# A change to a kernel

A Trainium2 kernel in raw Bass. Each change is traced through the code before it is run; then its result is given, and at the end why.

## The inputs

From the reference program:

~~~python
kernel_name = 'mk_audio_tower_d2_tok_audfeat256_r4_0ecc2e'
~~~

The reference program's inputs, by name, type and shape:

~~~text
x: float32 [8, 4, 750]
L0_tok_conv_w: float32 [9, 4, 4, 3]
L0_tok_conv_b: float32 [9, 4]
L0_tok_bn_gamma: float32 [9, 4]
L0_tok_bn_beta: float32 [9, 4]
L0_tok_bn_mean: float32 [9, 4]
L0_tok_bn_var: float32 [9, 4]
L0_tok_out_w: float32 [64, 4, 1]
L0_tok_out_b: float32 [64]
L0_attn_Q: float32 [8, 32, 64]
L0_attn_K: float32 [8, 32, 64]
L0_attn_VO: float32 [8, 64, 64]
L0_ffn_gate_w: float32 [64, 8]
L0_ffn_gate_b: float32 [8]
L0_ffn_w1: float32 [8, 64, 256]
L0_ffn_b1: float32 [8, 256]
L0_ffn_w2: float32 [8, 256, 64]
L0_ffn_b2: float32 [8, 64]
L1_attn_pos_phases: float32 [4096, 32]
L1_attn_window_deltas: float32 [5]
L1_attn_mc_w: float32 [64, 64]
L1_attn_mc_b: float32 [64]
L1_attn_hop_w1: float32 [96, 64]
L1_attn_hop_b1: float32 [64]
L1_attn_hop_w2: float32 [64, 132]
L1_attn_hop_b2: float32 [132]
L1_attn_cpe_w: float32 [64, 32]
L1_attn_cpe_b: float32 [32]
L1_attn_ve_w: float32 [64, 64]
L1_attn_ve_b: float32 [64]
L1_attn_kce_w: float32 [64, 64]
L1_attn_kce_b: float32 [64]
L1_attn_ksk_w1: float32 [128, 64]
L1_attn_ksk_b1: float32 [64]
L1_attn_ksk_w2: float32 [64, 32]
L1_attn_ksk_b2: float32 [32]
L1_attn_sg_w1: float32 [64, 32]
L1_attn_sg_b1: float32 [32]
L1_attn_sg_w2: float32 [32, 1]
L1_attn_sg_b2: float32 [1]
L1_attn_ln_g: float32 [64]
L1_attn_ln_b: float32 [64]
L1_attn_out_w: float32 [64, 64]
L1_attn_out_b: float32 [64]
L1_ffn_router_w1: float32 [64, 32]
L1_ffn_router_b1: float32 [32]
L1_ffn_router_w2: float32 [32, 6]
L1_ffn_router_b2: float32 [6]
L1_ffn_expert_w1: float32 [6, 64, 64]
L1_ffn_expert_b1: float32 [6, 64]
L1_ffn_expert_w2: float32 [6, 64, 64]
L1_ffn_expert_b2: float32 [6, 64]
L1_ffn_expert_w3: float32 [6, 64, 64]
L1_ffn_expert_b3: float32 [6, 64]
~~~

## The kernel

This version passes the check below. Parts that the changes do not touch are left out, as marked.

~~~python
from contextlib import ExitStack
import concourse.bass as bass
import numpy as np
from concourse import mybir
F32 = mybir.dt.float32
BF16 = mybir.dt.bfloat16
U32 = mybir.dt.uint32
ALU = mybir.AluOpType
ACT = mybir.ActivationFunctionType
AX = mybir.AxisListType.X
B, CIN, L, D = 8, 4, 750, 64
NP, NJ, R = 4, 6, 125
NT, NG = NP * NJ, NP * NJ * 2
HALF = L // 2
# ... lines 15 to 35 left out
NBIAS = 861
def build(nc, t, out):
    with ExitStack() as ctx:
# ... lines 39 to 41 left out
        psum = ctx.enter_context(nc.psum_tensor("psum", [128, 8, 512], F32))
        bank = [psum[:, i, :] for i in range(8)]
# ... lines 44 to 56 left out
        bias = sb("bias", [128, NBIAS])
# ... lines 58 to 60 left out
        big = sb("big", [128, 2])
        WCOLS = [("gw", 16), ("hop1", 128), ("hop2", 264), ("wta", 320), ("ksk1", 128), ("ksm", 128), ("sg1", 64), ("ksk2", 64), ("sg2", 2), ("outw", 128),
                 ("rw1", 64), ("rw2", 12), ("b1", 16), ("b2", 4), ("e1b", 3), ("e2b", 3), ("kb", 1), ("sgb1", 1),
                 ("hopb", 1), ("rb1", 1), ("lng", 1), ("lnb", 1)]
        wall = sb("wall", [128, sum(n for _, n in WCOLS)])
        W, at = {}, 0
# ... lines 67 to 75 left out
        ASIZE = 37660
        arena = sb("arena", [128, ASIZE])
        def view(at, shape, dt=F32, parts=128):
            n = int(np.prod(shape))
            w = n if dt != BF16 else (n + 1) // 2
            assert at + w <= ASIZE, (at, shape)
            v = arena[0:parts, at:at + w]
            if dt != F32:
                v = v.bitcast(dt)
            if len(shape) > 1:
                dims = [f"d{i}" for i in range(len(shape))]
                v = v.rearrange(f"p ({' '.join(dims)}) -> p {' '.join(dims)}", **dict(zip(dims[1:], shape[1:])))
            return v, at + w
        Fw, at = view(0, [NB * KT, 160], parts=96)
        Wout1, at = view(at, [NS * B, D], parts=97)
        Wout = Wout1[0:96]
        P4, at = view(at, [256], parts=4)
        W96, at = view(at, [256], parts=96)
        xc1, at = view(at, [SEG], parts=97)
        xc = xc1[0:96]
        xs, at = view(at, [SEG], parts=96)
        xr, at = view(at, [SEG], parts=96)
        bmask, at = view(at, [B], parts=96)
        m24, at = view(at, [NS * B], parts=96)
        R4, at = view(at, [96], parts=4)
        bn, at = view(at, [3, NB], parts=96)
        ppt, at = view(at, [NJ * R], parts=PP)
        phases, at = view(at, [NJ * PP + WN], parts=R)
        ppx, at = view(at, [NJ, PP], parts=R)
        qload, at = view(at, [2, 2, 192])
        voload, at = view(at, [2, 4, D])
        early = [("hop1b", 128), ("kskb", 128), ("kcet", 128), ("kce", 64), ("kb1", 1), ("kceb", 1)]
        wearly, at = view(at, [sum(n for _, n in early)])
# ... lines 109 to 115 left out
        assert at <= ASIZE - 3 * 768
        PPF = sb("PPF", [128, L])
        QH, at = view(0, [B, 2, L])
        KH, at = view(at, [B, 2, L])
        CT, at = view(at, [2, 4, L])
        PR, at = view(at, [4, 2, 2 * THIRD], parts=R)
        NS_, at = view(at, [3, THIRD], BF16)
        MX, at = view(at, [2, 2, 4], parts=R)
        M1, at = view(at, [2, 4], parts=R)
        MR, at = view(at, [2, 4], parts=R)
        NM, at = view(at, [2, 64], BF16, parts=R)
        MT, at = view(at, [2, 126], BF16, parts=12)
        RD, at = view(at, [2, 4], parts=R)
        OT, at = view(at, [8, D], parts=R)
        OC, at = view(at, [2, 8, D + 1], parts=R)
        RC, at = view(at, [2, 8], parts=R)
        OR, at = view(at, [D], parts=R)
        XSQ, at = view(at, [NJ, D], parts=R)
        lnb, at = view(at, [4, NJ], parts=R)
        LG, at = view(at, [NJ, E0], parts=R)
        LD, at = view(at, [NJ, E0], parts=R)
        EQ, at = view(at, [NJ, E0], parts=R)
        OH, at = view(at, [NJ, E0], parts=R)
        SO, at = view(at, [NJ + 1, E0], parts=R)
        PX, at = view(at, [NJ, E0], parts=R)
        r1, at = view(at, [9, NJ], parts=R)
        w1p, at = view(0, [4, F0])
        w2e, at = view(at, [E0, 2, D])
        XB, at = view(at, [4, 8, 128])
        XBT, at = view(at, [4, 2 * CH])
        HM, at = view(at, [2, 2, 2, 2 * CH])
        YT, at = view(at, [4, 2 * CH])
        msk = SQ[:, 0, :]
        mski = msk.bitcast(U32)
        assert at <= ASIZE - 3 * 768
        HG, at = view(0, [2 * L])
        KG, at = view(at, [2 * L])
        SG, at = view(at, [2 * L])
        CX, at = view(at, [2 * L])
        CV1 = at + NJ * 256
        CV, at = view(at, [3 * NJ, 2, 2, D], parts=R)
        TC1 = at + 2 * NJ * 128
        CS0 = at
        TC, at = view(at, [6 * NJ, PH, PP], parts=R)
        TK1 = at + NJ * 128
        TK, at = view(at, [3 * NJ, 2, 2, PP], parts=R)
        SC1 = at + 2 * NJ * 128
        SC, at = view(at, [6 * NJ, PH, PP], parts=R)
        SK1 = at + NJ * 128
        SK, at = view(at, [3 * NJ, 2, 2, PP], parts=R)
        both = 6 * NJ * PH * PP + 3 * NJ * 4 * PP
        CS = arena[0:R, CS0:CS0 + 2 * both].rearrange("r (i n p) -> r i n p", i=2, p=PP)
        KS = arena[0:R, CS0 + 6 * NJ * PH * PP:CS0 + 6 * NJ * PH * PP + 2 * both]\
# ... lines 169 to 171 left out
        QF, at = view(at, [8, 2 * R])
        PT, at = view(at, [4, 4, PH, PP], parts=R)
        UV, at = view(at, [2, 4, PP], parts=R)
        UT, at = view(at, [4, 4, PP], parts=R)
        SM, at = view(at, [4, 2, 2, R], parts=R)
        ST, at = view(at, [2, NJ, 2, D])
        WS, at = view(at, [NG * PH], parts=R)
        WA, at = view(at, [4, NG * PH], parts=R)
        WE, at = view(at, [2 * NJ * PH, WN], parts=R)
        WX, at = view(at, [2 * NJ * PH, WN], parts=R)
        GA, at = view(at, [6, NG], parts=R)
        hdl, at = view(at, [WN], parts=R)
        WG, at = view(at, [NJ, 10], parts=R)
        pos1, at = view(at, [L])
        assert at <= ASIZE - 3 * 768, at
# ... lines 187 to 193 stand in the diff
        SEL, at = view(at, [3, 2, D])
        ramp, at = view(at, [6])
        b3r, at = view(at, [2, D])
        GP, at = view(at, [2, 2 * NJ, D], parts=R)
        RH, at = view(at, [2, L])
        GL, at = view(at, [2 * NJ, E1], parts=R)
        GE, at = view(at, [2 * NJ, E1], parts=R)
        GO, at = view(at, [2 * NJ, E1], parts=R)
        GC, at = view(at, [2 * NJ, E1], parts=R)
        GW, at = view(at, [2 * NJ, E1], parts=R)
# ... lines 204 to 209 stand in the diff
                S[n] = ctx.enter_context(nc.semaphore(n))
        sem(*[f"bank_full{i}" for i in range(8)], *[f"bank_free{i}" for i in range(8)])
        sem(*[f"{what}{k}" for k in range(4) for what in ("centred", "squared", "variance", "normed")])
        sem("dve_chain", "act_chain", "pool_chain", "rstd0")
        sem("zeroed", "dma_conv", "dma_weights", "consts", "w96", "conv_w", "bn_var", "bn_rstd",
            "conv_x", "vo_ready", "xbuf_zero",
            "ppt", "ppf", "trig_r", "trig_done")
# ... lines 217 to 223 stand in the diff
            "route1", "route1_ex", "route1_pad", "select", "shift_rows", "out_bias", "out_scaled", "stored")
        gathered = [S["gathered0"], S["gathered1"], S["gathered2"], S["gathered3"]]
        full = [S[f"bank_full{i}"] for i in range(8)]
        free = [S[f"bank_free{i}"] for i in range(8)]
        jobs = {}
        def take(pe, name):
            k = len(jobs)
            jobs[name] = k
            if k >= 8:
                pe.wait_ge(free[k % 8], k // 8)
            return bank[k % 8], full[k % 8]
        def filled(eng, name):
            k = jobs[name]
            eng.wait_ge(full[k % 8], k // 8 + 1)
            return bank[k % 8], free[k % 8]
        def emptied(eng, name):
            k = jobs[name]
            eng.wait_ge(free[k % 8], k // 8 + 1)
        def pairs(buf, p):
            return buf[:, p].rearrange("r j a d -> r (j a) d")
        def held(p):
            return slice(NJ * (p % 3), NJ * (p % 3) + NJ)
        def held2(p):
            return slice(2 * NJ * (p % 3), 2 * NJ * (p % 3) + 2 * NJ)
# ... lines 248 to 265 left out
        steps1 = [(p, th, ep) for p in range(NP) for th in range(2) for ep in range(3)]
# ... lines 267 to 270 left out
        todo = [("step", k) for k in range(len(steps1) + 3)]
# ... lines 272 to 275 left out
        for x in range(NT + 16):
# ... lines 277 to 302 left out
            for _ in range(PER if x >= FIRST else 0):
                k = todo[0][1]
                if x > gate_at[steps1[min(k, len(steps1) - 1)][0]] + 3:
# ... lines 306 to 375 left out
        before = [("proj", 0, 0, qk, th, a) for th in range(2) for qk in range(2) for a in range(2)]
# ... lines 377 to 379 left out
        after = [("out", b, j, h) for j in range(4, NJ) for h in range(2)]
# ... lines 381 to 451 left out
        def _(pe):
# ... lines 453 to 529 left out
            def ring(job):
# ... lines 531 to 584 left out
                elif kind == "pos":
                    b = job[1]
                    pe.wait_ge(S["onehot"], b + 1)
# ... lines 588 to 680 left out
            pe.wait_ge(S["w_late"], 16 * 3)
# ... lines 682 to 705 left out
            def expert_back(e):
                emptied(pe, ("y", e, 0))
                emptied(pe, ("y", e, 1))
                for h in range(2):
                    ps, done = take(pe, ("yb", e, h))
# ... lines 711 to 722 left out
            def hidden(p):
                for h in range(2):
                    emptied(pe, ("xt", 1, p, h))
                for th in range(2):
                    cols = slice(p * L + th * HALF, p * L + (th + 1) * HALF)
                    own = slice(p % 2 * L + th * HALF, p % 2 * L + (th + 1) * HALF)
                    for name, w in (("hop", W["hop1"]), ("sg", W["sg1"])):
                        ps, done = take(pe, (name, p, th))
                        pe.matmul(ps[0:w.shape[1], 0:HALF], w, XT[:, cols], start=True, stop=True).then_inc(done, 1)
                    if th == 0:
                        pe.wait_ge(S["cx"], p + 1)
                    ps, done = take(pe, ("ksk", p, th))
                    pe.matmul(ps[:, 0:HALF], W["ksk1"], XT[:, cols], start=True, stop=False)
                    pe.matmul(ps[:, 0:HALF], W["ksm"], CX[:, own], start=False, stop=True).then_inc(done, 1)
            def tokens(p, h):
                if h == 0:
                    for th in range(2):
                        emptied(pe, ("ksk", p, th))
                    pe.wait_ge(S["hop_act"], 2 * (p + 1))
                for i in range(NJ * p + 3 * h, NJ * p + 3 * h + 3):
                    cols = slice(i * R, (i + 1) * R)
                    own = slice((i - p // 2 * 2 * NJ) * R, (i - p // 2 * 2 * NJ + 1) * R)
                    ps, done = take(pe, ("tok", i))
                    pe.matmul(ps[0:R, 0:320], XT[:, cols], W["wta"], start=True, stop=True)
                    pe.matmul(ps[0:R, 320:384], KG[:, own], W["ksk2"], start=True, stop=True).then_inc(done, 1)
                    ps, done = take(pe, ("ao", i))
# ... lines 749 to 751 left out
            def gate_sums(p):
                pe.wait_ge(S["gate"], p + 1)
                for name, m in (("gcum", triu), ("gtot", ones)):
                    ps, done = take(pe, (name, p))
                    pe.matmul(ps[0:R, 0:2 * NJ], m[0:R, 0:R], GA[:, 0, 2 * NJ * p:2 * NJ * (p + 1)],
                              start=True, stop=True).then_inc(done, 1)
            def features(x):
# ... lines 759 to 762 left out
                for a in range(2):
                    ps, done = take(pe, ("qf", x, a))
                    pe.transpose(ps[:, 0:R], QQ[:, g + a, :], ident[0:R, 0:R])
                    pe.transpose(ps[:, R:2 * R], FF[:, g + a, :], ident[0:R, 0:R]).then_inc(done, 1)
            def masked(x):
                p, j = divmod(x, NJ)
                g = 2 * NJ * (p % 3) + 2 * j
                for k in range(2):
                    ps, done = take(pe, ("sm", x, k))
                    for a in range(2):
                        if k == 0:
                            emptied(pe, ("qf", x, a))
# ... lines 775 to 777 left out
                if j < NJ - 1:
                    ps, done = take(pe, ("state", x))
# ... lines 780 to 784 left out
            def retrieved(x):
                p, j = divmod(x, NJ)
                g = 2 * NJ * (p % 3) + 2 * j
                emptied(pe, ("sm", x, 0))
                emptied(pe, ("sm", x, 1))
                if j:
                    pe.wait_ge(S["state"], p * (NJ - 1) + j)
                ps, done = take(pe, ("ret", x))
# ... lines 793 to 800 left out
            def product(p):
                pe.wait_ge(S["out_scaled"], 1)
                for h in range(2):
                    emptied(pe, ("xt", 2, p, h))
                for h in range(2):
                    ps, done = take(pe, ("product", p, h))
                    for n in range(3):
                        c = p * L + (3 * h + n) * R
# ... lines 809 to 811 left out
            def router(p):
                if p == 0:
                    pe.wait_ge(S["w_late"], 16 * 11)
                for th in range(2):
                    emptied(pe, ("xt", 3, p, th))
                for th in range(2):
                    cols = slice(p * L + th * HALF, p * L + (th + 1) * HALF)
                    ps, done = take(pe, ("rh", p, th))
                    pe.matmul(ps[0:64, 0:HALF], W["rw1"], XT[:, cols], start=True, stop=True).then_inc(done, 1)
            def logit(p):
                for th in range(2):
                    emptied(pe, ("rh", p, th))
                ps, done = take(pe, ("lg", p))
# ... lines 825 to 828 left out
            def gates(p):
                if p == 0:
                    pe.wait_ge(S["select"], 1)
                pe.wait_ge(S["route1_pad"], p + 1)
                for th in range(2):
                    ps, done = take(pe, ("gt", p, th))
                    for n in range(3):
                        j = 3 * th + n
                        last = pe.transpose(ps[:, n * R:(n + 1) * R],
# ... lines 838 to 843 stand in the diff
                for a in range(2):
                    r = slice(64 * a, 64 * a + 64)
                    ps, done = take(pe, ("l1", k, a))
                    pe.matmul(ps[:, 0:HALF], e1w[r, ep, :], XT[r, cols], start=True, stop=True,
                              tile_position=(64 * a, 0)).then_inc(done, 1)
            def gate_spread(k):
                p, th, ep = steps1[k]
                emptied(pe, ("gt", p, th))
                for a in range(2):
                    r = slice(64 * a, 64 * a + 64)
                    ps, done = take(pe, ("gate", k, a))
                    pe.matmul(ps[:, 0:HALF], SEL[r, ep].rearrange("r e d -> r (e d)"),
                              GT[r, p % 2, th * HALF:(th + 1) * HALF], start=True, stop=True,
                              tile_position=(64 * a, 0)).then_inc(done, 1)
            def layer2(k):
                ep = steps1[k][2]
                for a in range(2):
                    emptied(pe, ("l1", k, a))
                    ps, done = take(pe, ("l2", k, a))
                    pe.matmul(ps[:, 0:HALF], e2w[:, ep, :], H1[(2 * k + a) % 4], start=True, stop=True)\
# ... lines 864 to 872 stand in the diff
                              start=True, stop=False, tile_position=(0, 64 * a))
                for ep in range(3):
                    for a in range(2):
                        last = pe.matmul(ps[64 * a:64 * a + 64, 0:HALF], e3w[:, ep, :], H2[6 * (n % 2) + 2 * ep + a],
                                         start=False, stop=(ep == 2), tile_position=(0, 64 * a))
                last.then_inc(done, 1)
            def turned(n):
                emptied(pe, ("l3", n))
                ps, done = take(pe, ("yt", n))
# ... lines 882 to 885 left out
            ps, done = take(pe, "out_bias")
            pe.matmul(ps[0:R, 0:128], QF[:, 0, 0:R], W["outw"], start=True, stop=True).then_inc(done, 1)
            for event in events:
# ... lines 889 to 902 left out
                elif kind == "retrieved":
                    retrieved(x)
                elif kind == "product":
                    product(event[2])
                elif kind == "router":
# ... lines 908 to 913 stand in the diff
                    if x < len(steps1):
                        layer1(x)
                    if 1 <= x <= len(steps1):
                        gate_spread(x - 1)
                        layer2(x - 1)
# ... lines 919 to 923 left out
        def _(sp):
# ... lines 925 to 956 left out
            sp.dma_start(w1p[0:64], t["L0_ffn_w1"][0:4].rearrange("e d f -> d e f")).then_inc(S["w_late"], 16)
            sp.dma_start(w1p[64:128], t["L0_ffn_w1"][4:8].rearrange("e d f -> d e f")).then_inc(S["w_late"], 16)
            sp.dma_start(w2e.rearrange("f e h d -> f (e h) d"),
                         t["L0_ffn_w2"].rearrange("e (h f) d -> f (e h) d", h=2)).then_inc(S["w_late"], 16)
            sp.wait_ge(S["scattered"], 16 * NG)
# ... lines 962 to 965 left out
            for e in range(4):
                emptied(sp, ("yb", e, 0))
                emptied(sp, ("yb", e, 1))
                sp.dma_start(ybuf[2 * e * ROWS:2 * (e + 1) * ROWS].rearrange("(r c) d -> r (c d)", r=128),
                             XB[:, e].rearrange("r c x -> r (c x)")).then_inc(S["y_stored"], 16)
            sp.wait_ge(S["late_zero"], 1)
            for a in range(2):
                r = slice(64 * a, 64 * a + 64)
                w2, w3 = (t["L1_ffn_expert_w" + str(n)].rearrange("(ep e) d h -> e d ep h", e=2) for n in (2, 3))
                sp.dma_start(e1w[r].rearrange("d ep (e h) -> d (ep e) h", e=2),
                             t["L1_ffn_expert_w1"].rearrange("e d h -> d e h")).then_inc(S["w_late"], 16)
                sp.dma_start(e2w[r, :, 64 * a:64 * a + 64], w2[a]).then_inc(S["w_late"], 16)
                sp.dma_start(e3w[r], w3[a]).then_inc(S["w_late"], 16)
                sp.dma_start(b3r[64 * a:64 * a + E1, a, :], t["L1_ffn_expert_b3"]).then_inc(S["w_late"], 16)
            for n in range(2 * NP):
                p, th = divmod(n, 2)
                emptied(sp, ("yt", n))
# ... lines 983 to 987 left out
        def _(pool):
            n_ = [0]
            def link(ins):
                n_[0] += 1
                ins.then_inc(S["pool_chain"], 1)
                pool.wait_ge(S["pool_chain"], n_[0])
# ... lines 994 to 1050 left out
            for job in order:
# ... lines 1052 to 1093 left out
                elif kind == "choose":
                    b = job[1]
                    pool.wait_ge(S["onehot"], b + 1)
# ... lines 1097 to 1105 left out
                elif kind == "slots":
                    b = job[1]
                    tiles = slice(NJ * b, NJ * b + NJ)
# ... lines 1109 to 1119 left out
                elif kind == "scatter":
# ... lines 1121 to 1123 left out
                    pool.indirect_dma_start(out=xbuf, out_offset=bass.IndirectOffsetOnAxis(ap=slot_in[:, g:g + 1],
                                                                                           axis=0),
                                            in_=XN[:, p, j, a, :], in_offset=None, bounds_check=E0 * ROWS - 1,
                                            oob_is_err=False).then_inc(S["scattered"], 16)
            pool.memset(big[:, 0:1], 1.0e4).then_inc(S["big"], 1)
            pool.memset(big[:, 1:2], -1.0e4).then_inc(S["big"], 1)
# ... lines 1130 to 1137 left out
            pool.iota(out=pos1, pattern=[[1, L]], base=1, channel_multiplier=0,
# ... lines 1139 to 1147 left out
            for event in events:
                kind, x = event[0:2]
                if kind == "weights":
                    g = slice(2 * NJ * x, 2 * NJ * (x + 1))
# ... lines 1152 to 1156 left out
                elif kind == "room":
                    k = jobs[("ao", NT - 1)]
                    pool.wait_ge(full[k % 8], k // 8 + 1)
                    pool.memset(b3r, 0.0)
                    pool.memset(e2w, 0.0).then_inc(S["late_zero"], 1)
                    link(pool.memset(GP, 0.0))
                    for n in range(4):
                        link(pool.iota(out=ramp[32 * n:32 * n + 32, :], pattern=[[1, 6]], base=0,
# ... lines 1165 to 1170 stand in the diff
                ps, done = filled(act, ("conv", i))
                if i == 0:
                    act.wait_ge(S["w96"], 1)
                act.activation(xr, ps[0:96, 0:SEG], ACT.Relu, bias=W96[:, PAR + i:PAR + i + 1]).then_inc(done, 1)
                if i == 4:
                    for qk in range(2):
                        for a in range(2):
                            ps, done = filled(act, ("qkp", qk, a))
                            act.wait_ge(S["zeroed"], 1)
                            act.activation(qkp[:, a, qk, :], ps[:, 0:256], ACT.Copy).then_inc(done, 1)
                if i == 5:
                    ps, done = filled(act, "kcet")
                    act.activation(W["kcet"][0:64, 0:64], ps[0:64, 0:64], ACT.Copy)
                    act.activation(W["kcet"][0:64, 64:128], ps[0:64, 0:64], ACT.Copy).then_inc(done, 1)
                    ps2, done2 = filled(act, "kb")
                    act.activation(W["kb"], ps2[:, 0:1], ACT.Identity, bias=W["kb1"]).then_inc(done2, 1)
                    for h in range(2):
                        ps, done = filled(act, ("ppt", h))
                        act.activation(ppt[:, h * HALF:(h + 1) * HALF], ps[0:PP, 0:HALF], ACT.Copy)\
                           .then_inc(done, 1)
                if i == 6:
                    ps, done = filled(act, "ksm")
                    for a in range(2):
                        r = slice(64 * a, 64 * a + 64)
                        last = act.activation(W["ksm"][r, 64 * a:64 * a + 64], ps[r, 0:64], ACT.Copy)
                    last.then_inc(done, 1)
                    for h in range(2):
                        ps, done = filled(act, ("ppf", h))
                        act.activation(PPF[:, h * HALF:(h + 1) * HALF], ps[:, 0:HALF], ACT.Identity, bias=W["hopb"])\
                           .then_inc(done, 1)
            for n, (half, s) in enumerate(halves):
                if n % 2:
                    ps, done = filled(act, ("h0", half, s))
                    act.activation(H[:, :, 2 * s + half].rearrange("r p a d -> r a p d"),
                                   ps[0:R, :].rearrange("r (a p d) -> r a p d", a=2, p=NP), ACT.Copy).then_inc(done, 1)
# ... lines 1206 to 1213 left out
            def to_xt(k, p):
                for h in range(2):
                    ps, done = filled(act, ("xt", k, p, h))
                    act.activation(XT[:, p * L + h * HALF:p * L + (h + 1) * HALF], ps[:, 0:HALF], ACT.Copy)\
# ... lines 1218 to 1222 left out
            act.activation(trig[:, 0, :], trig[:, 0, :], ACT.Sin, bias=halfpi[0:R, :], scale=-1.0)\
               .then_inc(S["trig_done"], 1)
            to_xt(0, 0)
            def projected(job):
# ... lines 1227 to 1229 left out
                act.activation((QH if qk == 0 else KH)[:, p + NP * a, g, th * HALF:(th + 1) * HALF],
                               ring_bank[k % RB][:, 0:HALF], ACT.Copy,
# ... lines 1232 to 1239 left out
            def ctx_out(m):
# ... lines 1241 to 1244 left out
                act.activation(CT[:, b % 2, hp, th * THIRD:(th + 1) * THIRD], ctx_bank[:, 0:THIRD], ACT.Copy)\
                   .then_inc(S["ctx_out"], 1)
            def copied(job):
# ... lines 1248 to 1252 left out
                act.activation(OC[:, n % 2, 4 * h:4 * h + 4, :], ring_bank[k % RB][0:R, 0:4 * (D + 1)]
                               .rearrange("r (h c) -> r h c", c=D + 1), ACT.Copy).then_inc(ring_free[k % RB], 1)
            def weigh(b):
                act.wait_ge(S["route_ld"], b + 1)
                act.activation(LD, LD, ACT.Exp).then_inc(S["route_ex"], 1)
# ... lines 1258 to 1273 left out
            def copy_out(name, dst):
                ps, done = filled(act, name)
                k = jobs[name]
                act.activation(dst, ps[0:dst.shape[0], 0:dst.shape[1]], ACT.Copy).then_inc(done, 1)
            for e in range(4):
                copy_out(("xbt", e, 0), XBT[:, e, 0:CH])
            for kind, e in ffn_order:
                if kind == "h1":
                    for fh in range(2):
                        for nn in range(2):
                            ps, done = filled(act, ("h1", e, 0, fh, nn))
                            act.activation(HM[:, e % 2, 0, fh, nn * CH:(nn + 1) * CH], ps[:, 0:CH], ACT.Relu,
                                           bias=W["b1"][:, 2 * e + fh:2 * e + fh + 1]).then_inc(done, 1)
                elif kind == "y":
                    for nn in range(2):
                        ps, done = filled(act, ("y", e, nn))
                        act.activation(YT[:, e, nn * CH:(nn + 1) * CH], ps[:, 0:CH], ACT.Identity,
                                       bias=W["b2"][:, e:e + 1]).then_inc(done, 1)
                else:
                    copy_out(("yb", e, 0), XB[0:RW, e, 0:4, :].rearrange("r c d -> r (c d)"))
            def hidden(p):
                for th in range(2):
                    own = slice(p % 2 * L + th * HALF, p % 2 * L + (th + 1) * HALF)
                    emptied(act, ("hop", p, th))
                    act.activation(HG[:, own], HG[:, own], ACT.Gelu).then_inc(S["hop_act"], 1)
                    for name, dst, b_, w in (("sg", SG, W["sgb1"], 64), ("ksk", KG, W["kb"], 128)):
                        ps, done = filled(act, (name, p, th))
                        act.activation(dst[0:w, own], ps[0:w, 0:HALF], ACT.Gelu, bias=b_[0:w, :]).then_inc(done, 1)
            def squash(p):
                for i in range(NJ * p, NJ * p + NJ):
                    emptied(act, ("ao", i))
# ... lines 1305 to 1308 left out
                g = slice(2 * NJ * p, 2 * NJ * (p + 1))
                act.activation(GA[:, 0, g].rearrange("r (n c) -> r n c", c=2), WG[:, :, 8:10], ACT.Sigmoid).then_inc(S["gate"], 1)
# ... lines 1311 to 1317 left out
            def cosines(p):
# ... lines 1319 to 1321 left out
                for i, x in enumerate(phases_of(p, TC, TK)):
                    act.wait_ge(S["absd"], 2 * p + i + 1)
                    act.activation(x, x, ACT.Sin, bias=halfpi[0:R, :], scale=-PI).then_inc(S["cosines"], 1)
            def memory_features(q):
                p, c = divmod(q, 3)
                g = slice(2 * NJ * (p % 3) + 4 * c, 2 * NJ * (p % 3) + 4 * c + 4)
                tiles = slice(NJ * (p % 3) + 2 * c, NJ * (p % 3) + 2 * c + 2)
                act.wait_ge(S["rg"], p + 1)
                act.wait_ge(S["gate"], p + 1)
                for n in range(4):
                    v = CV[:, tiles.start + n // 2, n % 2, 1, :]
                    act.activation(v, v, ACT.Copy, scale=GA[:, 0, 4 * q + n:4 * q + n + 1])
                act.wait_ge(S["prod"], q + 1)
                for n in range(4):
                    key = 4 * (tiles.start + n // 2) + n % 2
                    act.activation(QQ[:, g.start + n, 64:128].rearrange("r (i p) -> r i p", i=2), KS[:, :, key, :],
                                   ACT.Copy, scale=GA[:, 5, 4 * q + n:4 * q + n + 1])
                for i, x in ((0, TK), (1, SK)):
                    act.activation(FF[:, g, 64 + 32 * i:96 + 32 * i].rearrange("r (j a) p -> r j a p", a=2),
                                   x[:, tiles, 1], ACT.Copy)
                    last = act.activation(FF[:, g, 32 * i:32 * i + 32].rearrange("r (j a) p -> r j a p", a=2),
                                          trig[:, i, 2 * c * PP:(2 * c + 2) * PP]
                                          .rearrange("r (j p) -> r j p", p=PP)
                                          .unsqueeze(2).to_broadcast([R, 2, 2, PP]), ACT.Copy)
                last.then_inc(S["memory"], 1)
            def feature_tiles(x):
                for a in range(2):
                    ps, done = filled(act, ("qf", x, a))
# ... lines 1350 to 1352 left out
                    act.activation(QF[:, (2 * x + a) % 8, :], ps[:, 0:2 * R], ACT.Copy).then_inc(done, 1)
            def retrieved_out(x):
                p, j = divmod(x, NJ)
                ps, done = filled(act, ("ret", x))
                act.wait_ge(S["h_pre"], p + 1)
                act.activation(XN[:, p, j].rearrange("r a d -> r (a d)"), ps[0:R, 0:128], ACT.Copy)\
                   .then_inc(done, 1)
            def router_hidden(p):
                for th in range(2):
                    ps, done = filled(act, ("rh", p, th))
# ... lines 1363 to 1365 left out
                    act.activation(RH[0:64, p % 2, th * HALF:(th + 1) * HALF], ps[0:64, 0:HALF], ACT.Relu,
                                   bias=W["rb1"][0:64, :]).then_inc(done, 1)
# ... lines 1368 to 1375 left out
            def gate_tiles(p):
# ... lines 1377 to 1379 left out
                for th in range(2):
                    ps, done = filled(act, ("gt", p, th))
# ... lines 1382 to 1384 left out
                    act.activation(GT[:, p % 2, th * HALF:(th + 1) * HALF], ps[:, 0:HALF], ACT.Copy).then_inc(done, 1)
            def hidden1(k):
                ep = steps1[k][2]
                for a in range(2):
                    ps, done = filled(act, ("l1", k, a))
                    if k >= 2:
                        n = jobs[("l2", k - 2, a)]
                        act.wait_ge(full[n % 8], n // 8 + 1)
                    act.activation(H1[(2 * k + a) % 4], ps[:, 0:HALF], ACT.Relu, bias=W["e1b"][:, ep:ep + 1])\
                       .then_inc(done, 1)
            def summed(n):
                ps, done = filled(act, ("l3", n))
                if n >= 2:
# ... lines 1398 to 1411 stand in the diff
            act.wait_ge(full[k % 8], k // 8 + 1)
            act.activation(W["outw"], W["outw"], ACT.Copy, scale=W["lng"]).then_inc(S["out_scaled"], 1)
            for event in events:
                kind, x = event[0:2]
                if kind == "centre":
                    squares(x, event[2], xn_flat(event[2]))
# ... lines 1418 to 1439 left out
                elif kind == "weighed":
                    last_softmax(x)
                elif kind == "gates":
                    gate_tiles(x)
                elif kind == "step":
# ... lines 1445 to 1451 stand in the diff
        def _(dve):
            n_ = [0]
            def link(ins):
                n_[0] += 1
                ins.then_inc(S["dve_chain"], 1)
                dve.wait_ge(S["dve_chain"], n_[0])
            link(dve.memset(Fw, 0.0))
            ps, done96 = filled(dve, "w96")
# ... lines 1460 to 1465 left out
            for s in range(NS):
                r = slice(32 * s, 32 * s + 32)
# ... lines 1468 to 1477 left out
            dve.sem_inc(S["w96"], 1)
            dve.sem_inc(done96, 1)
            for i in range(NB):
# ... lines 1481 to 1483 left out
                if i == 5:
                    dve.wait_ge(S["dma_prep"], 16 * len(prep))
                    for h2 in range(2):
                        r = slice(64 * h2, 64 * h2 + 64)
# ... lines 1488 to 1490 left out
                emptied(dve, ("conv", i))
# ... lines 1492 to 1494 left out
                if i == 6:
                    x0, x1 = phases, trig[:, 0, :]
                    dve.tensor_scalar(x0[:, NJ * PP:], bias[0:R, WD:WD + WN], 0.1, None, ALU.mult)
# ... lines 1498 to 1504 left out
            for n, (half, s) in enumerate(halves):
                if n % 2 == 0:
                    ps, done = filled(dve, ("h0", half, s))
                    dve.tensor_copy(H[:, :, 2 * s + half].rearrange("r p a d -> r a p d"),
                                    ps[0:R, :].rearrange("r (a p d) -> r a p d", a=2, p=NP)).then_inc(done, 1)
            for half, s in halves:
                emptied(dve, ("h0", half, s))
# ... lines 1512 to 1541 left out
            for job in before:
                if job[0] == "proj" and job[3] == 1:
# ... lines 1544 to 1546 left out
                    dve.tensor_copy(KH[:, p + NP * a, g, th * HALF:(th + 1) * HALF], ring_bank[k % RB][:, 0:HALF])\
                       .then_inc(ring_free[k % RB], 1)
            for job in order:
# ... lines 1550 to 1574 left out
                elif job[0] == "xt":
                    _, which, b, h = job
                    p, a = b % NP, b // NP
                    r = slice(0, 128) if which < 2 else slice(64 * a, 64 * a + 64)
                    dve.tensor_copy(XT[r, p * L + h * HALF:p * L + (h + 1) * HALF], ps[r, 0:HALF])\
                       .then_inc(done, 1)
                elif job[0] == "logits":
                    dve.tensor_tensor(LG, ps[0:R, 0:NJ * E0].rearrange("r (g e) -> r g e", e=E0),
                                      rows(bias[0:R, GB:GB + E0], NJ), ALU.add).then_inc(done, 1)
                    ring_emptied(dve, job)
                elif job[0] == "choose":
                    link(dve.reduce_max(mx, LG, AX))
                    dve.tensor_tensor(LD, LG, over(mx, NJ, E0), ALU.subtract).then_inc(S["route_ld"], 1)
# ... lines 1588 to 1590 left out
                    dve.tensor_tensor(OH, rows(iota8, NJ), over(im, NJ, E0), ALU.is_equal).then_inc(S["onehot"], 1)
                elif job[0] == "pos":
                    b = job[1]
                    link(dve.tensor_tensor(PX, ps[0:R, 0:NJ * E0].rearrange("r (g e) -> r g e", e=E0), OH, ALU.mult))
                    dve.sem_inc(done, 1)
                    dve.wait_ge(S["route_ex"], b + 1)
# ... lines 1597 to 1644 left out
            dve.wait_ge(S["big"], 2)
# ... lines 1646 to 1658 left out
            def residual(p):
# ... lines 1660 to 1662 left out
                dve.tensor_tensor(v, v, rows(bias[0:R, OBX:OBX + 128], NJ), ALU.add).then_inc(S["h_pre"], 1)
# ... lines 1664 to 1676 left out
            def tokens_out(p, h):
                for i in range(NJ * p + 3 * h, NJ * p + 3 * h + 3):
                    n = NJ * (p % 3) + i - NJ * p
                    ps, done = filled(dve, ("tok", i))
                    dve.tensor_tensor(CV[:, n].rearrange("r a c d -> r (a c d)"), ps[0:R, 0:256],
                                      bias[0:R, CVB:CVB + 256], ALU.add)
                    dve.tensor_tensor(TK[:, n].rearrange("r k a p -> r (k a p)"), ps[0:R, 256:384],
                                      bias[0:R, KSB:KSB + 128], ALU.add).then_inc(done, 1)
                    ps, done = filled(dve, ("ao", i))
                    dve.tensor_tensor(TC[:, 2 * n:2 * n + 2].rearrange("r g h p -> r (g h p)"), ps[0:R, 0:256],
                                      bias[0:R, TCB:TCB + 256], ALU.add)
                    if p and i == NJ * p:
                        dve.wait_ge(S["gate"], p)
                    dve.tensor_tensor(WG[:, i - NJ * p], ps[0:R, 256:266], bias[0:R, WGB:WGB + 10], ALU.add)\
                       .then_inc(done, 1)
            def widths(p):
                if p == 0:
                    link(dve.tensor_tensor(hdl, bias[0:R, WD:WD + WN], bias[0:R, WD:WD + WN], ALU.mult))
# ... lines 1695 to 1702 left out
            def weights(p):
# ... lines 1704 to 1715 left out
                ps, done = filled(dve, ("gcum", p))
                ps2, done2 = filled(dve, ("gtot", p))
                g = slice(2 * NJ * p, 2 * NJ * (p + 1))
                dve.tensor_copy(GA[:, 2, g], ps2[0:R, 0:2 * NJ]).then_inc(done2, 1)
                emptied(dve, ("gtot", p))
# ... lines 1721 to 1726 left out
                emptied(dve, ("gcum", p))
                dve.tensor_scalar(GA[:, 4, g], GA[:, 4, g], 1.0, None, ALU.max).then_inc(S["gc"], 1)
            def chunk(q):
                p, c = divmod(q, 3)
                g = slice(2 * NJ * (p % 3) + 4 * c, 2 * NJ * (p % 3) + 4 * c + 4)
# ... lines 1732 to 1757 left out
            def masked(x):
                p, j = divmod(x, NJ)
                for k2 in range(2):
                    ps, done = filled(dve, ("sm", x, k2))
# ... lines 1762 to 1766 left out
                if j < NJ - 1:
                    ps, done = filled(dve, ("state", x))
# ... lines 1769 to 1775 left out
                    dve.sem_inc(done, 1)
            ng = 2 * NJ
            m1, i1, d2, x2, ww, w1_, m2, t2 = (g1[:, i, :] for i in range(8))
            def choices(p):
                ps, done = filled(dve, ("lg", p))
                link(dve.tensor_tensor(GL, ps[0:R, 0:ng * E1].rearrange("r (g e) -> r g e", e=E1),
                                       rows(bias[0:R, RB2:RB2 + E1], ng), ALU.add))
                dve.sem_inc(done, 1)
# ... lines 1784 to 1813 left out
                    k = jobs[("gt", p - 2, 1)]
                    dve.wait_ge(full[k % 8], k // 8 + 1)
                dve.tensor_copy(GP[:, p % 2, :, 0:E1], GW)\
                   .then_inc(S["route1_pad"], 1)
            def gated(k):
                n, ep = divmod(k, 3)
# ... lines 1820 to 1833 stand in the diff
                v = H[:, p, 3 * th:3 * th + 3].rearrange("r j a d -> r (j a d)")
                dve.tensor_tensor(v, v, ps[0:R, 0:3 * 128], ALU.add).then_inc(done, 1)
            ps, done = filled(dve, "out_bias")
            link(dve.tensor_tensor(bias[0:R, OBX:OBX + 128].rearrange("r (a d) -> r a d", a=2),
                                   ps[0:R, 0:128].rearrange("r (a d) -> r a d", a=2),
                                   rows(bias[0:R, OB:OB + D], 2), ALU.add))
            dve.sem_inc(S["out_bias"], 1)
            dve.sem_inc(done, 1)
            for event in events:
# ... lines 1843 to 1863 left out
                elif kind == "product":
                    p = event[2]
                    for h in range(2):
                        ps, done = filled(dve, ("product", p, h))
# ... lines 1868 to 1870 left out
                elif kind == "centre":
                    p = event[2]
                    for i in range(NJ if x == 2 else 0):
                        emptied(dve, ("ret", NJ * p + i))
                    for h in range(2 if x == 3 else 0):
                        emptied(dve, ("product", p, h))
                    centre(x, p, pairs(XN if x == 2 else H, p), pairs(XN, p))
                elif kind == "variance":
# ... lines 1879 to 1884 stand in the diff
                    if 1 <= x <= len(steps1):
                        gated(x - 1)
                    if x >= 5 and x % 3 == 2:
                        added(x // 3 - 1)
_INS = ['x', 'L0_tok_conv_w', 'L0_tok_conv_b', 'L0_tok_bn_gamma', 'L0_tok_bn_beta', 'L0_tok_bn_mean',
        'L0_tok_bn_var', 'L0_tok_out_w', 'L0_tok_out_b', 'L0_attn_Q', 'L0_attn_K', 'L0_attn_VO',
# ... lines 1891 to 1898 left out
def kernel(**inputs):
# ... lines 1900 to 1907 left out
    out = nc.dram_tensor("out_0", (B, L, D), F32, kind="ExternalOutput").ap()
# ... lines 1909 to 1911 left out
~~~

## The check

Each version is built for the chip and then run in the instruction-level simulator with its race detector on. The run must end, and the outputs must be finite and agree with the reference within bounds. A version can fail by a data race, a semaphore race, a deadlock, NaN or inf, wrong values, a read of memory that it has not written, or a refusal by the build. The simulator fills memory that was never written with NaN and refuses most reads of bytes that still belong to an earlier tile. The race detector takes semaphore waits and drains, with what follows from them, as order. Queue order serves between TensorE's matmuls and transposes, except in the row-tile case below; on another engine it does not order a compute instruction's write after an earlier compute instruction's read, whatever the distance. It also counts as data races, when nothing orders them, two engines on one PSUM bank and 32-partition quadrant, reads included; two matmuls from different row tiles of one tiling mode into one bank and quadrant; and two Pool instructions in which different Q7 cores both read or both write the same 16 partitions, the cores being counted from each operand's start partition. A wait on an engine's compute instruction covers its earlier compute instructions. Most reads of SBUF or PSUM bytes last written under another tensor's name are refused, padding included.

## Change 1, to the kernel above

~~~diff
--- before.py
+++ after.py
@@ -187,7 +187,7 @@
         H2 = [arena[:, at_ + n * HALF:at_ + n * HALF + HALF] for at_ in (CV1, TC1, SC1) for n in range(4)]
         H1 = [arena[:, at_ + n * HALF:at_ + n * HALF + HALF] for at_ in (TK1, SK1) for n in range(2)]
         GT, _ = view(CV1 + NJ * 256, [2, L])
-        H2R = [arena[:, TC1 + 2 * NJ * 128 + n * HALF:TC1 + 2 * NJ * 128 + n * HALF + HALF] for n in range(4)]
+        GS = [arena[:, TC1 + 2 * NJ * 128 + n * HALF:TC1 + 2 * NJ * 128 + n * HALF + HALF] for n in range(4)]
         e1w, at = view(0, [3, 128])
         e2w, at = view(at, [3, 128])
         e3w, at = view(at, [3, D])
@@ -204,6 +204,8 @@
         g1, at = view(at, [8, 2 * NJ], parts=R)
         YS, at = view(at, [2, HALF])
         assert at <= 4 * 2 * L, at
+        BB, at_b = view(at - 2 * HALF, [3 * 130])
+        assert at_b <= 4 * 2 * L, at_b
         S = {}
         def sem(*names):
             for n in names:
@@ -217,7 +219,7 @@
         sem("ring_full", "ring_free0", "ring_free1", "ring_free2", "ring_free3", "v_ready", "mx_ready", "shift_in", "shift_dma0", "shift_dma1",
             "st_done", "exp_done", "pv_done", "ctx_out",
             "att_h", "rc_ready", "lnb_sum", "lnb_x", "lnb_ssq", "lnb_done", "onehot_sum", "pos_ready", "memory", "big_set", "dma_prep")
-        sem("late_zero", "w_late", "big", "route_ld", "route_ex", "onehot", "slots", "scattered", "xb_loaded0", "xb_loaded1", "xb_loaded2", "xb_loaded3",
+        sem("late_zero", "b2_laid", "w_late", "big", "route_ld", "route_ex", "onehot", "slots", "scattered", "xb_loaded0", "xb_loaded1", "xb_loaded2", "xb_loaded3",
             "y_stored", "gathered0", "gathered1", "gathered2", "gathered3",
             "pos", "cx", "hop_act", "tanh", "width", "gate", "warg", "wexp", "wab", "gc", "rg", "sines", "absd",
             "cosines", "prod", "qf_ready", "state", "h_pre", "lnx",
@@ -838,6 +840,12 @@
                                             GP[:, p % 2, 2 * j:2 * j + 2].rearrange("r a c -> r (a c)"),
                                             ident[0:R, 0:R])
                     last.then_inc(done, 1)
+            def bias3():
+                pe.wait_ge(S["b2_laid"], 1)
+                ps, done = take(pe, ("b3",))
+                for n in range(3):
+                    last = pe.matmul(ps[:, 0:D], BB[:, 128 * n:128 * n + 128], e3w[:, n, :], start=(n == 0), stop=(n == 2))
+                last.then_inc(done, 1)
             def layer1(k):
                 p, th, ep = steps1[k]
                 cols = slice(p * L + th * HALF, p * L + (th + 1) * HALF)
@@ -864,9 +872,11 @@
                         .then_inc(done, 1)
             def layer3(n):
                 p, th = divmod(n, 2)
+                if not n:
+                    emptied(pe, ("b3",))
                 for ep in range(3):
                     for a in range(2):
-                        emptied(pe, ("gate", 3 * n + ep, a))
+                        emptied(pe, ("l2", 3 * n + ep, a))
                 ps, done = take(pe, ("l3", n))
                 for a in range(2):
                     pe.matmul(ps[64 * a:64 * a + 64, 0:HALF], b3r[:, a, :], GT[:, p % 2, th * HALF:(th + 1) * HALF],
@@ -908,6 +918,8 @@
                     router(x)
                 elif kind == "logit":
                     logit(x)
+                    if not x:
+                        bias3()
                 elif kind == "gates":
                     gates(x)
                 elif kind == "step":
@@ -1165,6 +1177,13 @@
                                          channel_multiplier=-1, allow_small_or_imprecise_dtypes=True))
                     pool.tensor_scalar(SEL.rearrange("r p e d -> r (p e) d"), over(ramp, 6, D), 0.0, None,
                                        ALU.is_equal).then_inc(S["select"], 1)
+                    link(pool.memset(BB, 0.0))
+                    spots = BB.rearrange("h (ep c) -> h ep c", ep=3)
+                    for e in range(2):
+                        r = slice(64 * e, 64 * e + 64)
+                        pool.tensor_copy(spots[r, :, e], W["e2b"][r, :])
+                        link(pool.tensor_copy(spots[r, :, 64 + e], W["e2b"][r, :]))
+                    pool.tensor_scalar(W["e2b"], W["e2b"], -1.0, None, ALU.mult).then_inc(S["b2_laid"], 1)
         @block.scalar
         def _(act):
             for i in range(NB):
@@ -1398,14 +1417,12 @@
                     k = jobs[("yt", n - 2)]
                     act.wait_ge(full[k % 8], k // 8 + 1)
                 act.activation(YS[:, n % 2, :], ps[:, 0:HALF], ACT.Copy).then_inc(done, 1)
-            def hidden2(k):
-                ep = steps1[k][2]
+            def gates_out(k):
                 for a in range(2):
-                    ps, done = filled(act, ("l2", k, a))
+                    ps, done = filled(act, ("gate", k, a))
                     if k >= 2:
-                        emptied(act, ("gate", k - 2, a))
-                    act.activation(H2R[(2 * k + a) % 4], ps[:, 0:HALF], ACT.Relu, bias=W["e2b"][:, ep:ep + 1])\
-                       .then_inc(done, 1)
+                        emptied(act, ("l2", k - 2, a))
+                    act.activation(GS[(2 * k + a) % 4], ps[:, 0:HALF], ACT.Copy).then_inc(done, 1)
             act.wait_ge(S["dma_weights"], 16 * len(wd))
             act.activation(QF[:, 0, 0:R], ones[:, 0:R], ACT.Copy, scale=W["lnb"]).then_inc(S["shift_rows"], 1)
             k = jobs["out_bias"]
@@ -1445,7 +1462,7 @@
                     if x < len(steps1):
                         hidden1(x)
                     if 1 <= x <= len(steps1):
-                        hidden2(x - 1)
+                        gates_out(x - 1)
                     if x >= 4 and x % 3 == 1:
                         summed(x // 3 - 1)
         @block.vector
@@ -1820,14 +1837,17 @@
                 if k == 0:
                     i = jobs[("ret", 2 * NJ - 1)]
                     dve.wait_ge(full[i % 8], i // 8 + 1)
+                if k == 0:
+                    dve.wait_ge(S["b2_laid"], 1)
                 for a in range(2):
-                    emptied(dve, ("l2", k, a))
-                    g, done = filled(dve, ("gate", k, a))
+                    emptied(dve, ("gate", k, a))
+                    h, done = filled(dve, ("l2", k, a))
                     if n >= 2:
                         i = jobs[("l3", n - 2)]
                         dve.wait_ge(full[i % 8], i // 8 + 1)
-                    dve.tensor_tensor(H2[6 * (n % 2) + 2 * ep + a], H2R[(2 * k + a) % 4], g[:, 0:HALF], ALU.mult)\
-                       .then_inc(done, 1)
+                    floor = W["e2b"][:, ep:ep + 1]
+                    dve.scalar_tensor_tensor(H2[6 * (n % 2) + 2 * ep + a], h[:, 0:HALF], floor, GS[(2 * k + a) % 4],
+                                             ALU.max, ALU.mult).then_inc(done, 1)
             def added(n):
                 p, th = divmod(n, 2)
                 ps, done = filled(dve, ("yt", n))
@@ -1879,6 +1899,12 @@
                     variance(x, event[2])
                 elif kind == "logit":
                     choices(x)
+                    if not x:
+                        ps, done = filled(dve, ("b3",))
+                        dve.wait_ge(S["w_late"], 16 * 11)
+                        dve.tensor_tensor(b3r[0:64, 0], b3r[0:64, 0], ps[0:64, 0:D], ALU.add)
+                        link(dve.tensor_tensor(b3r[64:128, 1], b3r[64:128, 1], ps[64:128, 0:D], ALU.add))
+                        dve.sem_inc(done, 1)
                 elif kind == "weighed":
                     route(x)
                 elif kind == "step":
~~~

### Trace

1. Hunks in order.
 - `H2R` becomes `GS`: the same four 375-word slots at `TC1 + 2*NJ*128`.
 - `BB` is a new view [128, 390] at `at - 2*HALF`, over the front of `YS`.
 - Semaphore `b2_laid` is added.
 - PE gains `bias3()`: job `("b3",)`, three matmuls of `BB` by `e3w`.
 - `layer3` waits for `b3` at n=0 and for `l2` jobs instead of `gate` jobs.
 - `bias3` is called in event logit 0.
 - Pool, in "room", fills `BB` and negates `W["e2b"]`.
 - ACT: `hidden2` becomes `gates_out`, which copies the gate bank to `GS`.
 - DVE: `gated` becomes one `scalar_tensor_tensor`; after `choices(0)` it adds `b3` into `b3r`.

2. Does the algebra hold? Before: relu(h + b)·g. Now: max(h, −b)·g, which equals relu(h + b)·g − b·g. The missing term passed through w3 is g·(W3ᵀb), linear in the gate, so it can join the row of `b3r` that multiplies that gate. `layer3` uses `b3r[:, a, :]` against `GT`, whose rows 64a+expert hold gates. The needed addition is therefore to row 64a + 2·ep + e of `b3r[:, a]`.

3. Does `BB` place the columns there? `spots[r, :, e]` is flat column 130·ep + e, and the matmul window n starts at 128·n. For ep=0: output rows 0, 1 and 64, 65. For ep=1: columns 130, 131, 194, 195 in window 128..255 give rows 2, 3, 66, 67. For ep=2: 260, 261, 324, 325 in 256..383 give rows 4, 5, 68, 69. No spot falls in a foreign window. Contraction partition 64e+h matches `e3w[r]`, loaded from half e of "(ep e)", and the old bias use `W["e2b"][:, ep:ep+1]` on the same partition order. Rows outside those twelve stay zero through `pool.memset(BB, 0.0)`. The result agrees with step 2.

4. Space: e1w 384, e2w 384, e3w 192, SEL 384, ramp 6, b3r 128, GP 1536, RH 1500, five of 72, g1 96 put `YS` at 4970..5719. `BB` is 4970..5359, below 6000. No growth.

5. Are the bytes under `BB` free when Pool writes them? They lie in `CX` (4500..5999). "room" first waits `full` of `("ao", NT - 1)`; PE's `ksk` matmuls that read `CX` stand earlier on PE, after `pe.wait_ge(S["cx"], p + 1)`. The Trainium skill's tensor engine page says matmuls complete in program order, so that wait covers those reads. The next tenant is `YS`, written by `summed(0)` after `l3(0)` is full; `l3(0)` follows the `b3` matmuls on PE. Both ends are ordered. Everything is under the name `arena`.

6. Pool's own chain. `link(pool.memset(BB, 0.0))` completes before the copies. For e=0 two copies write distinct columns, and the second is linked, covering the first. For e=1 the operands start at partition 64, so cores are counted differently; the link before and the link after separate them from full-height instructions. The Trainium skill's GPSIMD page warns that consecutive Pool instructions are no barrier between cores; here the waits on `pool_chain` supply it. The in-place negation comes after the last link, so the positive values have been read. Within one e both copies start at the same partition.

7. Has `W["e2b"]` arrived when Pool reads it? No wait of Pool's own on `dma_weights` is printed. A chain exists: ACT waits `dma_weights`, then writes `QF` and increments `shift_rows`; PE's `out_bias` reads that `QF`, and `("ao", 23)` comes later on PE. The PE wait on `shift_rows` is in left-out lines, as is the list `wd`. The printed lines show nothing against it. The old reader of e2b, ACT, is removed, so the negation collides with no printed bias read.

8. `bias3` inputs: `BB` by `b2_laid`; `e3w` by `w_late`. `bias3` prints no wait on `w_late`, but `router(0)` on PE holds `pe.wait_ge(S["w_late"], 16 * 11)` and logit(0) needs rh(0). The count: 3 early DMAs plus 2·4 is 11, so 176 means all have landed. Flags are start at n=0 and stop at n=2, in one bank, full 128 rows, 64 columns. Legal.

9. Can the `b2_laid` wait deadlock? PE has already passed `w_late` 176, which needs `late_zero`, which Pool sets inside "room" in front of the new code. After that the rest of "room" waits only on `pool_chain`. So `b2_laid` arrives. `b3` is emptied by DVE directly after `choices(0)`, and `choices(0)` needs `lg(0)`, taken just before `b3` on PE. Jobs after it shift by one bank through the `jobs` table, which PE fills before the other engines' blocks.

10. DVE's add to `b3r`: `dve.wait_ge(S["w_late"], 16 * 11)` covers the DMA, and the DMA itself came after the memset. Each add has one SBUF and one PSUM input, with start partition 0 or 64 in both. The second add is linked, covering the first; then `sem_inc(done)`. `layer3(0)` waits `emptied(pe, ("b3",))` before reading `b3r`. Closed.

11. `gated` operands: in0 is PSUM `h`, the scalar is a [128,1] column, in1 is SBUF `GS`. Only one tensor comes from PSUM; op order max then mult gives max(h, −b)·g. The negated column is ordered by `dve.wait_ge(S["b2_laid"], 1)` at k=0.

12. `GS` reuse. k=0: slots 0, 1; k=1: slots 2, 3; k=2 takes 0, 1 after `emptied(act, ("l2", 0, a))`, incremented by the DVE instruction that reads them. k=23: slots 2, 3 after l2(21). DVE's read follows `emptied(dve, ("gate", k, a))`, the ACT completion. `layer3(n)` now waits for l2 jobs 3n..3n+2, whose increments ride on the writers of `H2`. For n=7 that is k=21..23. Nothing still expects DVE to free the gate bank.

13. Is the first `GS` write too early now? It waits for gate(0) rather than l2(0). The bytes were `TC` of p=2. The only wait specific to `layer2(0)` is on l1(0), which ACT itself made free, plus a bank `take`. Gate(0) comes after `emptied(pe, ("gt", 0, 0))`, hence after DVE's `route1_pad`, and ACT has earlier passed `gate_tiles(0)`, which overwrites the p=2 third of `CV`. Its guarding waits (lines 1377 to 1384) are left out; no printed line opens a gap.

14. Steady-state deadlock, step x: PE runs l1(x), gate(x-1), l2(x-1); ACT runs hidden1(x), gates_out(x-1); DVE runs gated(x-1). Where step x-1 has six jobs and step x follows it directly, l2(x-1) reuses the banks of gate(x-2), freed by ACT one step before, and gate(x-1) reuses l1(x-1), freed earlier too. ACT's wait on l2(x-3) is met by an earlier DVE step. DVE's wait on l3(n-2) lies two groups back. No cycle.

15. Weighing: arithmetic, placement, ordering and operand rules close on printed lines; what remains is the unseen `wd` list and `shift_rows` wait of step 7 and the guard on the p=2 slots. The riskiest new access is `layer3`'s read of the amended `b3r`, closed by `emptied(pe, ("b3",))` after the linked add. The forecast is a pass.

Verdict before the run: it passes the check (chance of passing: 83 in 100).

### Result

The version passed the check. It also gave the right result on a Trainium2 chip.

## Why change 1 passed

A near version failed with a data race:

~~~text
PsumBankConflict: PSUM bank conflict (core 0): DVE READ(psum) and the earlier PE WRITE(psum) both use PSUM bank 2, partitions 0-31, and nothing orders them: the earlier instruction is PE instruction #5354 and engine DVE is only synchronized with PE instructions through #5342.
Prior Instruction I-8352 :  PE Matmult out=[dt.float32@psum_set+1088:[[4096, 125], [1, 64]]] in=[dt.float32@arena_set+32720:[[37660, 128], [1, 64]], dt.float32@arena_set+26182:[[37660, 128], [1, 125]]] start_tensor_calc=False stop_tensor_calc=True tile_size=(128, 128) tile_position=(0, 0)  update:S[bank_full2]++1
[cut]
~~~

From that version to this one:

~~~diff
--- before.py
+++ after.py
@@ -1903,7 +1903,7 @@
                         ps, done = filled(dve, ("b3",))
                         dve.wait_ge(S["w_late"], 16 * 11)
-                    dve.tensor_tensor(b3r[0:64, 0], b3r[0:64, 0], ps[0:64, 0:D], ALU.add)
-                    link(dve.tensor_tensor(b3r[64:128, 1], b3r[64:128, 1], ps[64:128, 0:D], ALU.add))
-                    dve.sem_inc(done, 1)
+                        dve.tensor_tensor(b3r[0:64, 0], b3r[0:64, 0], ps[0:64, 0:D], ALU.add)
+                        link(dve.tensor_tensor(b3r[64:128, 1], b3r[64:128, 1], ps[64:128, 0:D], ALU.add))
+                        dve.sem_inc(done, 1)
                 elif kind == "weighed":
                     route(x)
~~~

The change moves the bias out of the expert activation: `ALU.max` with the negated `W["e2b"]` leaves a term that is linear in the gate; `bias3()` computes what offsets it, and DVE adds that to `b3r` once.

The easiest place to break is the `b3` bank's reader on DVE. `choices` runs for every p, but `bias3()` is issued only under `if not x:`. In the passing version the two `b3r` additions and `dve.sem_inc(done, 1)` stand under the same `if not x:`, after `ps, done = filled(dve, ("b3",))`. So the bank is read once, after its `full` wait, and freed once.

In the near version those three lines stood outside the `if`. On later logit events they would run again with whatever `ps` and `done` the event loop last assigned (its "product" branch assigns both): foreign data added into `b3r`, a bank read without a new `full` wait, and a second increment of that bank's free semaphore. The message fits such a read, though the DVE instruction itself is cut: DVE READ of bank 2 against PE instruction #5354, with DVE synchronized only through #5342. The PE write has 125 partitions by 64 columns, so it is a later job in that bank, not `bias3`, whose output is `ps[:, 0:D]`. The rule comes from the check and the PSUM page: two engines on one bank and quadrant must be ordered.

The trace in hindsight. The forecast was right. Steps 9 and 10 decided it: the reader follows `filled(dve, ("b3",))`, and `emptied(pe, ("b3",))` holds `layer3(0)` until the linked addition is done. Neither step says that the additions must stay under `if not x:`, the point on which the near version failed.

Recounted and correct: `BB` at 4970 to 5359, columns 130·ep + e and 130·ep + 64 + e, eleven DMAs giving 176, slots for k=23.

Step 7 rested on the unseen `wd` list and `shift_rows` wait, and step 13 on the left-out guards in `gate_tiles`; the pass settles both for the simulator's schedule and race check.

To carry over. When a one-time job is added inside an event that recurs, check that its producer, its bank wait, its reads and its free increment all sit under the same condition, since a stale bank handle reads a later job's data unordered.
